# A change to a kernel

A Trainium2 kernel in raw Bass. Each change is traced through the code before it is run; then its result is given, and at the end why.

## The inputs

The reference program's inputs, by name, type and shape:

~~~text
x: float32 [1, 256, 256]
ctx_1024: float32 [1, 4096, 256]
mask_BxS2_bf1: bool [1, 4096]
L0_xattn_ln_x_g: float32 [256]
L0_xattn_ln_x_b: float32 [256]
L0_xattn_ln_l_g: float32 [256]
L0_xattn_ln_l_b: float32 [256]
L0_xattn_qn_g: float32 [64]
L0_xattn_kn_g: float32 [64]
L0_xattn_Wq: float32 [256, 1024]
L0_xattn_Wkv: float32 [256, 2048]
L0_xattn_Wout: float32 [1024, 256]
L0_xattn_bout: float32 [256]
L0_attn_Wq: float32 [256, 256]
L0_attn_bq: float32 [256]
L0_attn_Wk: float32 [256, 256]
L0_attn_bk: float32 [256]
L0_attn_Wv: float32 [256, 256]
L0_attn_bv: float32 [256]
L0_attn_Wo: float32 [256, 256]
L0_attn_bo: float32 [256]
L0_attn_Wfc: float32 [256, 256]
L0_attn_bfc: float32 [256]
L0_attn_proj: float32 [44, 16]
L0_ffn_Wg: float32 [256, 8]
L0_ffn_W1: float32 [8, 256, 1024]
L0_ffn_b1: float32 [8, 1024]
L0_ffn_W2: float32 [8, 1024, 256]
L0_ffn_b2: float32 [8, 256]
L0_ffn_Ws1: float32 [256, 1024]
L0_ffn_bs1: float32 [1024]
L0_ffn_Ws2: float32 [1024, 256]
L0_ffn_bs2: float32 [256]
~~~

## The kernel

This version passes the check below. Parts that the changes do not touch are left out, as marked.

~~~python
from contextlib import ExitStack
import concourse.bass as bass
from concourse import mybir
ALU = mybir.AluOpType
ACT = mybir.ActivationFunctionType
AX_X = mybir.AxisListType.X
F32 = mybir.dt.float32
F32R = mybir.dt.float32r
U32 = mybir.dt.uint32
P = 128
D = 256
KD = D // P
NQ = 256
QT = NQ // P
NCTX = 4096
CT = NCTX // P
NT = CT + QT
H = 16
DH = 64
INNER = H * DH
NPASS = H // 4
NU = NT // 2
STEPS = NPASS * NT
# ... lines 24 to 30 left out
PAIR = 2 * M
NPAIR = H // 2
VW = DHP + 1
FEAT_EPS = 1e-4
E = 8
# ... lines 36 to 42 left out
        self.c, self.per, self.i, self.ring = c, per, i, ring or per
# ... lines 44 to 75 left out
class ExpertWeights:
    def __init__(self, keep, sem):
        self.keep = keep
# ... lines 79 to 91 stand in the diff
    return a["L0_xattn_Wq"].rearrange("(k p) (t n) -> t p k n", p=P, t=NPASS)
def perceiver_kernel(nc, a, out):
    with ExitStack() as outer:
        def sem(name):
            return outer.enter_context(nc.semaphore(name))
        def keep(name, shape, dt=F32):
            return outer.enter_context(nc.sbuf_tensor(name, shape, dt))
        x_res = keep("x_res", [P, QT, D])
        ident = keep("ident", [P, P])
        ones = keep("ones", [P, P])
        neg_half = keep("neg_half", [P, QT * H])
        fw = PerformerWeights(lambda name, shape, dt=F32: keep("f_" + name, shape, dt), sem)
        ew = ExpertWeights(keep, sem)
        attention(nc, sem, a, x_res, ident, ones, neg_half, fw, ew)
        with ExitStack() as scope:
            ew.rest(lambda name, shape, dt=F32: scope.enter_context(nc.sbuf_tensor(name, shape, dt)))
# ... lines 108 to 113 left out
        last = nc.tensor.matmul(out, stationary(k, s), moving(k, m), start=n == 0, stop=n == len(terms) - 1)
    return last
def keep_busy(nc, out, stationary, moving, count):
    for _ in range(count):
        nc.tensor.matmul(out, stationary, moving, start=True, stop=True, skip_group_check=True)
def attention(nc, sem, a, x_res, ident, ones, neg_half, fw, ew):
    V_RING = 6
    P_RING = 4
    with ExitStack() as ctx:
        def ring(n, name, shape, dt=F32):
            return [ctx.enter_context(nc.sbuf_tensor(f"{name}{b}", shape, dt)) for b in range(n)]
        xn = ring(1, "xn", [P, NT, KD, 2, P], F32R)[0]
# ... lines 126 to 131 stand in the diff
        stats, mean_var = ring(2, "stats", [P, 2, 6]), ring(2, "mean_var", [P, 2, 2])
        var_eps, rstd, mean_off = ring(2, "var_eps", [P, 2]), ring(2, "rstd", [P, 2]), ring(2, "mean_off", [P, 1])
        z = ring(2, "z", [P, 2, D])
        affine = ring(2, "affine", [P, KD, 2, P])
        wq_raw = ring(1, "wq_raw", [P, KD, D])[0]
        wq = ring(1, "wq", [P, KD, 2, D], F32R)[0]
        q_sq, qn = ring(1, "q_sq", [P, 2 * 4, DH])[0], ring(1, "qn", [P, QT, 2, P])[0]
        q_ss, q_rms = ring(1, "q_ss", [P, 2 * 4])[0], ring(1, "q_rms", [P, 2 * 4])[0]
        q_parts = ring(2, "q_parts", [P, 2, 2, NQ], F32R)
        w_raw = ring(1, "w_raw", [P, KD, 2 * D])[0]
        w_quad = ring(2, "w_quad", [P, KD, 2, 2 * D], F32R)
# ... lines 143 to 149 left out
        probs_sum = ring(2, "probs_sum", [P, 2, 2, NQ])
        heads_out = ring(1, "heads_out", [P, 2, NQ])[0]
        inverse = ring(1, "inverse", [P, 2, NQ])[0]
        wout = ring(1, "wout", [P, 2, D])[0]
        bout = ring(1, "bout", [P, D])[0]
# ... lines 155 to 161 stand in the diff
            sem("stats_done"), sem("aggr_done"), sem("eps_done"), sem("root_done"), sem("off_done"))
        z_first, z_second, zt_done, affine_done, xn_hi, xn_lo = (
            sem("z_first"), sem("z_second"), sem("zt_done"), sem("affine_done"), sem("xn_hi"), sem("xn_lo"))
        wq_in, wq_hi, wq_lo, col_done, mask_done, bound_done = (
# ... lines 166 to 169 left out
        w_in, w_hi, w_lo = sem("w_in"), sem("w_hi"), sem("w_lo")
# ... lines 171 to 173 left out
        s_done, exp_done, sum_done, pv_done = sem("s_done"), sem("exp_done"), sem("sum_done"), sem("pv_done")
# ... lines 175 to 195 stand in the diff
            def load_rows(g):
                sp.dma_start(rows[g % 3][:], ctx_rows[g - 1]).then_inc(rows_in[g % 3], 16)
            def load_weights(g):
                for s in range(2):
                    sp.dma_start(w_raw[:, :, s * D:(s + 1) * D], wkv_view(a)[g, s]).then_inc(w_in, 16)
            def load_wout(g):
                sp.dma_start(wout[:], a["L0_xattn_Wout"][g * D:(g + 1) * D, :].rearrange("(j p) n -> p j n", p=P)).then_inc(wout_in, 16)
# ... lines 203 to 211 stand in the diff
                load_rows(g)
            load_wout(0)
# ... lines 214 to 220 left out
            sp.dma_start(ew.w1_raw[0][:], a["ffn_W1"][0].rearrange("(k p) f -> p k f", p=P)).then_inc(ew.w1_in[0], 16)
            sp.dma_start(ew.w2_raw[0][:], a["ffn_W2"][0].rearrange("(t p) n -> p t n", p=P)).then_inc(ew.w2_in[0], 16)
            sp.dma_start(ew.b1[:], a["ffn_b1"]).then_inc(ew.b1_in, 16)
# ... lines 224 to 245 stand in the diff
                    pe.wait_ge(kn_done, n - 1)
                    pe.wait_ge(v_kept, n - 1)
                part_products(nc, kv_ps[b][:].rearrange("p s n -> p (s n)"), lambda k, s: xn[:, t, k, s, :],
                              lambda k, s: w_quad[g % 2][:, k, s, :]).then_inc(kv_done, 1)
            def transpose_z(u):
                pe.wait_ge(z_first, u + 1)
# ... lines 252 to 266 stand in the diff
                for j in range(QT):
                    last = part_products(nc, q_ps(t, j), lambda k, s: xn[:, j, k, s, :], lambda k, s: wq[:, k, s, :])
                last.then_inc(q_done, 1)
            def transpose_q(t):
                pe.wait_ge(qn_done, t + 1)
                for i in range(2):
                    for j in range(QT):
                        last = nc.tensor.transpose(q_ps(t, i)[:, j * P:(j + 1) * P], qn[:, j, i, :], ident[:])
                last.then_inc(qt_done, 1)
            def transpose_k(n):
                pe.wait_ge(kn_done, n + 1)
                if n >= 2:
                    pe.wait_ge(exp_done, 2 * (n - n % 2 - 2) + 1 + n % 2)
                for j in range(2):
# ... lines 281 to 302 stand in the diff
                for j in range(2):
                    for c in range(2):
                        last = nc.tensor.matmul(o_ps[g % 2][c * DH:(c + 1) * DH, j, :], v[n % V_RING][:, j, c, :],
                                                probs[n % P_RING][:, j, c, :], start=t == 0 and j == 0,
# ... lines 307 to 352 stand in the diff
                if ended(m - 2) is not None:
                    totals(ended(m - 2))
# ... lines 355 to 366 left out
        def _(act):
            act.dma_start(wq_raw[:], wq_view(a)[0]).then_inc(wq_in, 16)
# ... lines 369 to 381 stand in the diff
                    act.wait_ge(zt_done, u - 1)
                nc.scalar.activation(z[u % 2][:, 0, :], source(u)[:, 0, :], ACT.Identity,
                                     scale=rstd[u % 2][:, 0:1], bias=mean_off[u % 2][:]).then_inc(z_first, 1)
# ... lines 385 to 394 stand in the diff
                nc.scalar.activation(xn[:, 2 * u:2 * u + 2, :, 0, :].rearrange("p i k n -> p k i n"), affine[u % 2][:], ACT.Copy).then_inc(xn_hi, 1)
            def queries_hi(t):
                act.wait_ge(wq_in, 16 * (t + 1))
                if t:
                    act.wait_ge(q_done, t)
                nc.scalar.activation(wq[:, :, 0, :], wq_raw[:], ACT.Copy).then_inc(wq_hi, 1)
            def square_q(t):
                act.wait_ge(q_done, t + 1)
                nc.scalar.activation(q_sq[:].rearrange("p h d -> p (h d)"), o_ps[t % 2][:].rearrange("p i q -> p (i q)"), ACT.Square,
                                     scale=DH ** -0.5).then_inc(q_sq_done, 1)
# ... lines 405 to 407 left out
            def square(n):
# ... lines 409 to 411 left out
                nc.scalar.activation(k_sq[n % 2][:].rearrange("p j c d -> p (j c d)"), kv_ps[n % 2][:, 0, :], ACT.Square,
                                     scale=DH ** -0.5).then_inc(sq_done, 1)
# ... lines 414 to 420 stand in the diff
                act.wait_ge(kt_done, n + 1)
                if n >= 2:
                    act.wait_ge(s_done, 2 * (n - 1))
                nc.scalar.activation(kt[n % 2][:, 0, :], kt_ps(n), ACT.Copy).then_inc(kt_hi, 1)
            def weights(n):
                if n >= P_RING:
                    act.wait_ge(pv_done, n - P_RING + 1)
                    act.wait_ge(sum_done, 2 * (n - P_RING + 1))
                for c in range(2):
# ... lines 430 to 460 stand in the diff
                for n in (e - 2, e - 1):
# ... lines 462 to 492 stand in the diff
            def link(ins):
                count[0] += 1
                ins.then_inc(own, 1)
                dve.wait_ge(own, count[0])
            def statistics(u):
                b = u % 2
                if u == 0:
# ... lines 500 to 506 stand in the diff
                dve.wait_ge(stats_done, u + 1)
# ... lines 508 to 513 left out
            def offset(u):
                b = u % 2
                dve.wait_ge(root_done, u + 1)
                if u >= 2:
                    dve.wait_ge(z_first, u - 1)
                nc.vector.scalar_tensor_tensor(mean_off[b][:], mean_var[b][:, 0, 0:1], -1.0, rstd[b][:, 0:1], ALU.mult, ALU.mult).then_inc(off_done, 1)
            def center(u):
                b = u % 2
                if u >= 2:
                    dve.wait_ge(zt_done, u - 1)
                nc.vector.tensor_scalar(z[b][:, 1, :], source(u)[:, 1, :], mean_var[b][:, 1, 0:1], rstd[b][:, 1:2],
                                        ALU.subtract, ALU.mult).then_inc(z_second, 1)
            def rest(u):
# ... lines 527 to 532 stand in the diff
            def scale_q(t):
                dve.wait_ge(q_rms_done, t + 1)
                nc.vector.scalar_tensor_tensor(qn[:].rearrange("p j i (c d) -> p (j i c) d", d=DH),
                                               q_rms[:].unsqueeze(2).to_broadcast([P, 2 * 4, DH]), 1.0 / RMS_FLOOR,
                                               o_ps[t % 2][:].rearrange("p j (h d) -> p (j h) d", d=DH), ALU.min, ALU.mult).then_inc(qn_done, 1)
            def qt_rest(t):
                dve.wait_ge(qt_hi, t + 1)
                nc.vector.scalar_tensor_tensor(q_parts[t % 2][:, :, 1, :], o_ps[t % 2][:], gqk_col[:], q_parts[t % 2][:, :, 0, :].bitcast(F32),
                                               ALU.mult, ALU.subtract).then_inc(qt_lo, 1)
            def scale_k(n):
# ... lines 543 to 546 left out
                nc.vector.scalar_tensor_tensor(kn[n % 2][:], k_rms[n % 2][:].unsqueeze(3).to_broadcast([P, 2, 2, DH]), 1.0 / RMS_FLOOR,
# ... lines 548 to 554 stand in the diff
                seen, total = tile_mask[:, t:t + 1], probs_sum[g % 2][:, :, c, :]
# ... lines 556 to 561 left out
            def mean_square(n):
                dve.wait_ge(sq_done, n + 1)
                if n >= 2:
                    dve.wait_ge(rms_done, n - 1)
                nc.vector.reduce_sum(k_ss[n % 2][:], k_sq[n % 2][:], AX_X).then_inc(ss_done, 1)
# ... lines 567 to 663 stand in the diff
            def root(n):
                pool.wait_ge(ss_done, n + 1)
                if n >= 2:
# ... lines 667 to 675 stand in the diff
                if u == 0:
                    nc.gpsimd.tensor_scalar(var_eps[u % 2][:], mean_var[u % 2][:, :, 1], 1.0 + LN_EPS, LN_EPS ** 2, ALU.mult, ALU.add).then_inc(eps_done, 1)
                else:
                    nc.gpsimd.tensor_scalar(var_eps[u % 2][:], mean_var[u % 2][:, :, 1], LN_EPS, None, ALU.add).then_inc(eps_done, 1)
                pool.wait_ge(eps_done, u + 1)
                if u >= 2:
# ... lines 682 to 690 stand in the diff
            nc.gpsimd.memset(neg_half[:], -0.5).then_inc(const_done, 1)
            nc.gpsimd.memset(ident[:], 0.0).then_inc(ident_zeroed, 1)
            pool.wait_ge(ident_zeroed, 1)
            nc.gpsimd.affine_select(out=ident[:], in_=ident[:], compare_op=ALU.not_equal, fill=1.0,
                                    base=0, pattern=[[-1, P]], channel_multiplier=1).then_inc(ident_done, 1)
# ... lines 696 to 706 stand in the diff
            nc.gpsimd.memset(fw.proj_bd[:], 0.0).then_inc(fw.blocks_zeroed, 1)
            nc.gpsimd.memset(fw.diag_bd[:], 0.5 * DHP ** -0.5).then_inc(fw.blocks_started, 1)
            nc.gpsimd.memset(fw.pair_mask[:], 1.0).then_inc(fw.blocks_started, 1)
            for m in range(STEPS // 2):
# ... lines 711 to 727 stand in the diff
                        nc.gpsimd.affine_select(out=tile[:], in_=tile[:], compare_op=ALU.is_ge, fill=0.0, base=0,
                                                pattern=pattern, channel_multiplier=1).then_inc(fw.blocks_half, 1)
# ... lines 730 to 734 left out
        last = nc.vector.bn_stats(stats[:, j, :], src[:, j, :])
# ... lines 736 to 738 left out
        last = nc.vector.bn_aggr(mean_var[:, j, :], stats[:, j, :])
# ... lines 740 to 744 left out
        last = nc.vector.tensor_scalar(dst[:, j, :], src[:, j, :], mean_var[:, j, 0:1], rstd[:, j:j + 1],
                                       ALU.subtract, ALU.mult)
    return last
def performer(nc, sem, a, x_res, ident, ones, neg_half, fw, ew):
# ... lines 749 to 751 left out
    with ExitStack() as ctx:
        def sb(name, shape, dt=F32):
            return ctx.enter_context(nc.sbuf_tensor("f_" + name, shape, dt))
# ... lines 755 to 769 left out
        inverse = sb("inverse", [P, KD, NQ])
        o_t, h_t = sb("o_t", [P, KD, NQ]), sb("h_t", [P, KD, NQ])
        ps = ctx.enter_context(nc.psum_tensor("f_ps", [P, 8, 512], F32))
# ... lines 773 to 783 left out
        sums_done, o_done, inverse_done, ot_kept = sem("f_sums_done"), sem("f_o_done"), sem("f_inverse_done"), sem("f_ot_kept")
# ... lines 785 to 801 left out
        def _(sp):
# ... lines 803 to 805 left out
        def _(pool):
# ... lines 807 to 811 left out
            nc.gpsimd.tensor_tensor(ew.w1_first[:, :, 1, :], ew.w1_raw[0][:], ew.w1_first[:, :, 0, :].bitcast(F32),
# ... lines 813 to 818 stand in the diff
                keep_busy(nc, ps[:, bank, 0:D], ident[:], w["Wq"][:, 0, :], count)
# ... lines 820 to 1032 left out
def experts(nc, sem, a, x_res, ident, neg_half, ew):
# ... lines 1034 to 1037 left out
    with ExitStack() as ctx:
        def sb(name, shape, dt=F32):
            return ctx.enter_context(nc.sbuf_tensor("e_" + name, shape, dt))
# ... lines 1041 to 1050 left out
        zp = sb("zp", [P, KD, 2, NQ], F32R)
        logit_top, neg_top = sb("logit_top", [P, QT, 8]), sb("neg_top", [P, QT])
        gate_exp, gate_sum, gate_inv = sb("gate_exp", [P, QT, E]), sb("gate_sum", [P, QT]), sb("gate_inv", [P, QT])
# ... lines 1054 to 1060 stand in the diff
        act_f = sb("act_f", [P, FT, NQ])
        act_p = sb("act_p", [P, 2, FT, NQ], F32R)
        h_ps = ctx.enter_context(nc.psum_tensor("e_h_ps", [P, FT, NQ], F32))
        y_ps = [ctx.enter_context(nc.psum_tensor(f"e_y_ps{b}", [P, QT, D], F32)) for b in range(2)]
        gate_ps = ctx.enter_context(nc.psum_tensor("e_gate_ps", [P, 512], F32))
# ... lines 1066 to 1072 stand in the diff
            sem("e_zp_hi"), sem("e_zp_done"), sem("e_logits_done"), sem("e_neg_done"), sem("e_gate_exp_done"))
        share_done, share_t_done, share_t_kept, bias_done = (
# ... lines 1075 to 1079 left out
        def _(sp):
            sp.dma_start(wg[:], a["L0_ffn_Wg"].rearrange("(k p) e -> p k e", p=P)).then_inc(wg_in, 16)
            sp.dma_start(b2[:], a["ffn_b2"]).then_inc(b2_in, 16)
            def load(t):
                e = bass.ds(t.n, 1)
                sp.wait_ge(w1_lo, t.n - 1)
                sp.dma_start(w1_raw[t.slot][:], a["ffn_W1"][e].rearrange("e (k p) f -> p (e k) f", p=P)).then_inc(w1_in[t.slot], 16)
                sp.wait_ge(w2_lo, t.n - 1)
                sp.dma_start(w2_raw[t.slot][:], a["ffn_W2"][e].rearrange("e (t p) n -> p (e t) n", p=P)).then_inc(w2_in[t.slot], 16)
# ... lines 1089 to 1095 stand in the diff
                pool.wait_ge(w1_hi, t.n + 1)
                nc.gpsimd.tensor_tensor(w1[t.slot][:, :, 1, :], w1_raw[t.slot][:], w1[t.slot][:, :, 0, :].bitcast(F32),
                                        ALU.subtract).then_inc(w1_lo, 1)
# ... lines 1099 to 1106 left out
        def _(pe):
# ... lines 1108 to 1200 left out
        def _(dve):
            row_norm(nc, dve, own, eps_done, root_done, x_res, z, stats, mean_var, var_eps, rstd).then_inc(z_done, 1)
            count = [NORM_LINKS]
            def link(ins):
                count[0] += 1
                ins.then_inc(own, 1)
                dve.wait_ge(own, count[0])
# ... lines 1208 to 1219 left out
            def add(t):
# ... lines 1221 to 1235 left out
            nc.vector.tensor_tensor(zp[:, :, 1, :], zt[:], zp[:, :, 0, :].bitcast(F32), ALU.subtract).then_inc(zp_done, 1)
            dve.wait_ge(logits_done, 1)
# ... lines 1238 to 1245 stand in the diff
                link(nc.vector.tensor_scalar(gate[:, j, :], gate_exp[:, j, :], gate_inv[:, j:j + 1], None, ALU.mult))
                link(nc.vector.max(best[:, j, :], gate[:, j, :]))
# ... lines 1248 to 1270 left out
def store_result(nc, sem, out, x_res):
    with ExitStack() as ctx:
# ... lines 1273 to 1275 left out
        def _(sp):
# ... lines 1277 to 1300 left out
~~~

## The check

Each version is built for the chip and then run in the instruction-level simulator with its race detector on. The run must end, and the outputs must be finite and agree with the reference within bounds. A version can fail by a data race, a semaphore race, a deadlock, NaN or inf, wrong values, a read of memory that it has not written, or a refusal by the build. The simulator fills memory that was never written with NaN and refuses most reads of bytes that still belong to an earlier tile. The race detector takes semaphore waits and drains, with what follows from them, as order. Queue order serves between TensorE's matmuls and transposes, except in the row-tile case below; on another engine it does not order a compute instruction's write after an earlier compute instruction's read, whatever the distance. It also counts as data races, when nothing orders them, two engines on one PSUM bank and 32-partition quadrant, reads included; two matmuls from different row tiles of one tiling mode into one bank and quadrant; and two Pool instructions in which different Q7 cores both read or both write the same 16 partitions, the cores being counted from each operand's start partition. A wait on an engine's compute instruction covers its earlier compute instructions. Most reads of SBUF or PSUM bytes last written under another tensor's name are refused, padding included.

## Change 1, to the kernel above

~~~diff
--- before.py
+++ after.py
@@ -79,13 +79,14 @@
         self.w1_raw, self.w2_raw = [keep("w1_raw0", [P, KD, F])], [keep("w2_raw0", [P, FT, D])]
         self.b1 = keep("b1", [P, E + 1, FT])
         self.w1_in, self.w2_in = [sem(f"w1_in{b}") for b in range(2)], [sem(f"w2_in{b}") for b in range(2)]
-        self.b1_in = sem("b1_in")
+        self.b1_in, self.numbered = sem("b1_in"), sem("numbered")
         self.w1_hi, self.w1_lo, self.w2_hi, self.w2_lo = sem("w1_hi"), sem("w1_lo"), sem("w2_hi"), sem("w2_lo")
     def rest(self, stay):
         self.w1_raw.append(stay("w1_raw1", [P, KD, F]))
         self.w2_raw.append(stay("w2_raw1", [P, FT, D]))
         self.w1_first = stay("w1_first", [P, KD, 2, F], F32R)
         self.w2_first = stay("w2_first", [P, FT, 2, D], F32R)
+        self.number = stay("number", [P, E], mybir.dt.int32)
 def wkv_view(a):
     return a["L0_xattn_Wkv"].rearrange("(k p) (s g n) -> g s p k n", p=P, s=2, g=NPASS)
 def wq_view(a):
@@ -126,6 +127,7 @@
         tile_mask, mask_raw = ring(1, "tile_mask", [P, NT])[0], ring(1, "mask_raw", [P, CT], mybir.dt.uint8)[0]
         minus_bound, bound = ring(1, "minus_bound", [P, 1])[0], ring(1, "bound", [P, DH + 2])[0]
         gains = ring(1, "gains", [P, 2, 2, KD])[0]
+        unread = ring(1, "unread", [P, 1])[0]
         gq, gqk = ring(1, "gq", [P, 2, DH])[0], ring(1, "gqk", [P, DH])[0]
         gq_col, gqk_col = ring(1, "gq_col", [P, 2])[0], ring(1, "gqk_col", [P, 1])[0]
         rows = ring(3, "rows", [P, GT, D])
@@ -155,7 +157,8 @@
         kv_ps = [ctx.enter_context(nc.psum_tensor(f"kv_ps{b}", [P, 2, D], F32)) for b in range(2)]
         s_ps = [[ctx.enter_context(nc.psum_tensor(f"s_ps{h}{c}", [P, 2, NQ], F32)) for c in range(2)] for h in range(2)]
         o_ps = [ctx.enter_context(nc.psum_tensor(f"o_ps{b}", [P, 2, NQ], F32)) for b in range(2)]
-        x_in, gains_in, gq_in, mask_in = sem("x_in"), sem("gains_in"), sem("gq_in"), sem("mask_in")
+        x_in, gains_in, gains_x_in, gq_in, mask_in = sem("x_in"), sem("gains_in"), sem("gains_x_in"), sem("gq_in"), sem("mask_in")
+        rows_first = sem("rows_first")
         rows_in = [sem(f"rows_in{b}") for b in range(3)]
         ident_zeroed, const_done, ident_done, own = sem("ident_zeroed"), sem("const_done"), sem("ident_done"), sem("a_own")
         stats_done, aggr_done, eps_done, root_done, off_done = (
@@ -175,21 +178,40 @@
         kept_done, totals_done, inverse_done, out_kept, y_done, y_added = (
             sem("kept_done"), sem("totals_done"), sem("inverse_done"), sem("out_kept"), sem("y_done"), sem("y_added"))
         block = ctx.enter_context(nc.Block())
+        ahead, plan = 6, []
+        for u in range(NU):
+            if u >= ahead and (u - ahead) % 2 == 0:
+                plan.append((1, (u - ahead) // 2))
+            plan.append((0, u))
+        taken = sum(g for g, _ in plan)
+        plan += [(1, u) for u in range(taken, NU)] + [(g, u) for g in range(2, NPASS) for u in range(NU)]
+        place = {step: m for m, step in enumerate(plan)}
+        unit_of = {place[0, u] - 3: u for u in range(3, NU)}
         def exists(n):
             return 0 <= n < STEPS
+        def step(n):
+            g, u = plan[n // 2]
+            return g, 2 * u + n % 2
+        def last_step(g):
+            return 2 * place[g, NU - 1] + 1
         def source(u):
             return x_res[:] if u == 0 else rows[(u + 1) // 2 % 3][:, (u + 1) % 2 * 2:(u + 1) % 2 * 2 + 2, :]
-        def zt_ps(k):
-            return o_ps[1][:, k, :]
+        def zt_ps(u, k):
+            return (o_ps[1] if u <= 4 else s_ps[1][0])[:, k, :]
         def q_ps(t, i):
             return o_ps[t % 2][:, i, :]
+        def totals_ps(g):
+            return o_ps[g % 2] if g < NPASS - 1 else s_ps[1][0]
+        def y_ps(g):
+            return o_ps[g % 2] if g < NPASS - 1 else s_ps[1][1]
         def kt_ps(n):
             return s_ps[0][n % 2][:].rearrange("p i q -> p (i q)")[:, 0:2 * P]
         def ended(m):
-            g = (m + 1) // NU - 1
-            return g if 0 <= g < NPASS and (g + 1) * NU - 1 == m else None
+            return plan[m][0] if 0 <= m < len(plan) and plan[m][1] == NU - 1 else None
         def query_pair(t, stage):
-            return (NU - 3 if t == 1 else (t - 1) * NU + 9) + stage
+            return (2, 2 * NU - 4, 2 * NU + 9)[t - 1] + stage
+        def weights_pair(g):
+            return (2, max(place[0, NU - 1] + 3, NU + 6), 2 * NU + 12)[g - 1]
         @block.sync
         def _(sp):
             ctx_rows = a["ctx_1024"].rearrange("o (g j p) d -> g p (o j) d", p=P, j=GT)
@@ -203,9 +225,22 @@
             def load_queries(t):
                 sp.dma_start(wq_raw[:], wq_view(a)[t]).then_inc(wq_in, 16)
             sp.dma_start(x_res[:], a["x"].rearrange("o (j p) d -> p (o j) d", p=P)).then_inc(x_in, 16)
-            for g in range(1, 4):
+            sp.dma_start(rows[1][:, 0:2, :], ctx_rows[0][:, 0:2, :]).then_inc(rows_first, 16)
+            with nc.allow_non_contiguous_dma(reason="a vector onto partitions"):
+                for n, name in enumerate(("ln_l_g", "ln_l_b")):
+                    sp.dma_start(gains[:, 0, n, :], a["L0_xattn_" + name].rearrange("(k p) -> p k", p=P)).then_inc(gains_in, 16)
+                sp.dma_start(rows[1][:, 2:4, :], ctx_rows[0][:, 2:4, :]).then_inc(rows_in[1], 16)
+                for n, name in enumerate(("qn_g", "kn_g")):
+                    for c in range(2):
+                        sp.dma_start(gq_col[c * DH:(c + 1) * DH, n:n + 1], a["L0_xattn_" + name].rearrange("(p o) -> p o", o=1)).then_inc(gq_in, 16)
+                    sp.dma_start(gq[:, n, :], a["L0_xattn_" + name].partition_broadcast(P)).then_inc(gq_in, 16)
+            for g in range(2, 4):
                 load_rows(g)
             sp.dma_start(bout[:], a["L0_xattn_bout"].partition_broadcast(P)).then_inc(bout_in, 16)
+            sp.wait_ge(wq_lo, 1)
+            load_queries(1)
+            sp.wait_ge(w_lo, KD)
+            load_weights(1)
             for g in range(4, NG + 1):
                 sp.wait_ge(z_first, 2 * (g - 3) + 1)
                 sp.wait_ge(z_second, 2 * (g - 3) + 1)
@@ -224,22 +259,21 @@
             sp.wait_ge(fw.blocks_zeroed, 1)
             for h in range(H // KD):
                 sp.dma_start(fw.proj_bd[DHP * h:DHP * (h + 1), h, :], a["L0_attn_proj"]).then_inc(fw.proj_in, 16)
-            for g in range(1, NPASS):
+            for g in range(2, NPASS):
                 sp.wait_ge(wq_lo, g)
                 load_queries(g)
-                sp.wait_ge(w_lo, g)
+                sp.wait_ge(w_lo, KD * g)
                 load_weights(g)
-                if g >= 2:
-                    sp.wait_ge(y_done, g - 1)
-                    load_wout(g - 1)
+                sp.wait_ge(y_done, g - 1)
+                load_wout(g - 1)
             sp.wait_ge(y_done, NPASS - 1)
             load_wout(NPASS - 1)
         @block.tensor
         def _(pe):
             def project(n):
-                g, t, b = n // NT, n % NT, n % 2
+                (g, t), b = step(n), n % 2
                 if t == 0:
-                    pe.wait_ge(w_lo, g + 1)
+                    pe.wait_ge(w_lo, KD * (g + 1))
                 if g == 0:
                     pe.wait_ge(xn_lo, t // 2 + 1)
                 if n >= 2:
@@ -252,15 +286,17 @@
                 pe.wait_ge(z_second, u + 1)
                 if u:
                     pe.wait_ge(affine_done, u)
+                if u >= 5:
+                    pe.wait_ge(exp_done, 2 * (2 * (place[0, u] - 3) - 1) + 1)
                 for k in range(KD):
                     for i in range(2):
-                        last = nc.tensor.transpose(zt_ps(k)[:, i * P:(i + 1) * P], z[u % 2][:, i, k * P:(k + 1) * P], ident[:])
+                        last = nc.tensor.transpose(zt_ps(u, k)[:, i * P:(i + 1) * P], z[u % 2][:, i, k * P:(k + 1) * P], ident[:])
                 last.then_inc(zt_done, 1)
             def project_q(t):
                 if t == 0:
                     pe.wait_ge(xn_lo, 1)
                 elif t == 1:
-                    pe.wait_ge(affine_done, NU)
+                    pe.wait_ge(affine_done, 5)
                 else:
                     pe.wait_ge(y_added, t - 1)
                 pe.wait_ge(wq_lo, t + 1)
@@ -281,22 +317,24 @@
                     last = nc.tensor.transpose(kt_ps(n)[:, j * P:(j + 1) * P], kn[n % 2][:, j].rearrange("p c d -> p (c d)"), ident[:])
                 last.then_inc(kt_done, 1)
             def scores(n):
-                g, b = n // NT, n % 2
+                (g, t), b = step(n), n % 2
                 pe.wait_ge(kt_lo, n - n % 2 + 2)
-                if n % NT == 0:
+                if t == 0:
                     pe.wait_ge(qt_lo, g + 1)
                 if n >= 2:
                     pe.wait_ge(exp_done, 2 * (n - 1))
+                if b and unit_of.get(n // 2, 0) >= 5:
+                    pe.wait_ge(affine_done, unit_of[n // 2] + 1)
                 for j in range(2):
-                    for t, (s, m) in enumerate(((0, 0), (0, 1), (1, 0))):
+                    for term, (s, m) in enumerate(((0, 0), (0, 1), (1, 0))):
                         for c in range(2):
                             half = slice(c * DH, (c + 1) * DH)
                             last = nc.tensor.matmul(s_ps[b][c][:, j, :], kt[b][half, s, j * P:(j + 1) * P],
-                                                    q_parts[g % 2][half, j, m, :], start=t == 0, stop=t == 2)
-                            if j == 1 and t == 2:
+                                                    q_parts[g % 2][half, j, m, :], start=term == 0, stop=term == 2)
+                            if j == 1 and term == 2:
                                 last.then_inc(s_done, 1)
             def weight_v(n):
-                g, t = n // NT, n % NT
+                g, t = step(n)
                 if t == 0:
                     pe.wait_ge(qt_lo, g + 1)
                 pe.wait_ge(exp_done, 2 * n + 2)
@@ -307,46 +345,53 @@
                                                 stop=t == NT - 1 and j == 1, skip_group_check=True)
                 last.then_inc(pv_done, 1)
             def totals(g):
-                pe.wait_ge(sum_done, 2 * (g + 1) * NT)
-                pe.wait_ge(kept_done, g + 1)
+                pe.wait_ge(sum_done, 2 * (last_step(g) + 1))
+                if g < NPASS - 1:
+                    pe.wait_ge(kept_done, g + 1)
                 for j in range(2):
                     for c in range(2):
-                        last = nc.tensor.matmul(o_ps[g % 2][c * DH:(c + 1) * DH, j, :], ones[:, 0:DH], probs_sum[g % 2][:, j, c, :],
+                        last = nc.tensor.matmul(totals_ps(g)[c * DH:(c + 1) * DH, j, :], ones[:, 0:DH], probs_sum[g % 2][:, j, c, :],
                                                 start=True, stop=True)
                 last.then_inc(totals_done, 1)
             def project_out(g):
                 pe.wait_ge(wout_in, 16 * (g + 1))
-                pe.wait_ge(out_kept, 2 * (g + 1))
-                for i in range(QT):
-                    for j in range(2):
-                        last = nc.tensor.matmul(o_ps[g % 2][:, i, :], heads_out[:, j, i * P:(i + 1) * P], wout[:, j, :],
-                                                start=j == 0, stop=j == 1)
+                if g < NPASS - 1:
+                    pe.wait_ge(out_kept, 4 * (g + 1))
+                for j in range(2):
+                    for i in range(QT):
+                        pe.wait_ge(out_kept, 4 * g + 2 * j + i + 1)
+                        last = nc.tensor.matmul(y_ps(g)[:, i, :], heads_out[:, j, i * P:(i + 1) * P], wout[:, j, :],
+                                                start=i == 0 and j == 0, stop=j == 1, skip_group_check=True)
                 last.then_inc(y_done, 1)
             pe.wait_ge(ident_done, 1)
+            keep_busy(nc, s_ps[1][1][:, 0, 0:P], ident[:], ident[:], 14)
             transpose_z(0)
+            keep_busy(nc, s_ps[1][1][:, 0, 0:P], ident[:], ident[:], 12)
+            project_q(0)
             transpose_z(1)
-            project_q(0)
             project(0)
             project(1)
+            transpose_q(0)
             transpose_z(2)
-            transpose_q(0)
+            transpose_k(0)
+            transpose_k(1)
             for m in range(STEPS // 2 + 1):
                 e = 2 * m
                 for n in (e + 2, e + 3):
                     if exists(n):
                         project(n)
-                if ended(m - 6) is not None:
-                    project_out(ended(m - 6))
+                if ended(m - 7) is not None:
+                    project_out(ended(m - 7))
                 for n in (e, e + 1):
-                    if exists(n):
+                    if m and exists(n):
                         transpose_k(n)
                 for t in range(1, NPASS):
                     if m == query_pair(t, 0):
                         project_q(t)
-                    if m == query_pair(t, 1):
+                    if m == query_pair(t, 2):
                         transpose_q(t)
-                if m + 3 < NU:
-                    transpose_z(m + 3)
+                if m in unit_of:
+                    transpose_z(unit_of[m])
                 for n in (e - 2, e - 1):
                     if exists(n):
                         weight_v(n)
@@ -369,13 +414,11 @@
             for s in range(2):
                 act.dma_start(w_raw[:, :, s * D:(s + 1) * D], wkv_view(a)[0, s]).then_inc(w_in, 16)
             with nc.allow_non_contiguous_dma(reason="a vector onto partitions"):
-                for n, name in enumerate(("ln_l_g", "ln_l_b", "ln_x_g", "ln_x_b")):
-                    act.dma_start(gains[:, n // 2, n % 2, :], a["L0_xattn_" + name].rearrange("(k p) -> p k", p=P)).then_inc(gains_in, 16)
-                for n, name in enumerate(("qn_g", "kn_g")):
-                    act.dma_start(gq[:, n, :], a["L0_xattn_" + name].partition_broadcast(P)).then_inc(gq_in, 16)
-                    for c in range(2):
-                        act.dma_start(gq_col[c * DH:(c + 1) * DH, n:n + 1], a["L0_xattn_" + name].rearrange("(p o) -> p o", o=1)).then_inc(gq_in, 16)
+                for n, name in enumerate(("ln_x_g", "ln_x_b")):
+                    act.dma_start(gains[:, 1, n, :], a["L0_xattn_" + name].rearrange("(k p) -> p k", p=P)).then_inc(gains_x_in, 16)
             act.dma_start(mask_raw[:], a["mask_BxS2_bf1"]).then_inc(mask_in, 16)
+            act.wait_ge(const_done, 1)
+            nc.scalar.activation(unread[:], neg_half[:, 0:1], ACT.Exp)
             def center(u):
                 act.wait_ge(off_done, u + 1)
                 if u >= 2:
@@ -385,10 +428,14 @@
             def gain(u):
                 which = 0 if u == 0 else 1
                 act.wait_ge(zt_done, u + 1)
+                if u == 0:
+                    act.wait_ge(gains_in, 32)
+                if u == 1:
+                    act.wait_ge(gains_x_in, 32)
                 if u >= 2:
                     act.wait_ge(xn_lo, u - 1)
                 for k in range(KD):
-                    last = nc.scalar.activation(affine[u % 2][:, k].rearrange("p i n -> p (i n)"), zt_ps(k), ACT.Identity,
+                    last = nc.scalar.activation(affine[u % 2][:, k].rearrange("p i n -> p (i n)"), zt_ps(u, k), ACT.Identity,
                                                 scale=gains[:, which, 0, k:k + 1], bias=gains[:, which, 1, k:k + 1])
                 last.then_inc(affine_done, 1)
                 act.wait_ge(affine_done, u + 1)
@@ -414,7 +461,7 @@
             def keep_v(n):
                 if n >= V_RING:
                     act.wait_ge(pv_done, n - V_RING + 1)
-                t = n % NT
+                _, t = step(n)
                 nc.scalar.activation(v[n % V_RING][:].rearrange("p j c d -> p (j c d)"), kv_ps[n % 2][:, 1, :],
                                      ACT.Copy, scale=tile_mask[:, t:t + 1]).then_inc(v_kept, 1)
             def keep_kt(n):
@@ -430,31 +477,32 @@
                     act.wait_ge(s_done, 2 * n + 1 + c)
                     nc.scalar.activation(probs[n % P_RING][:, :, c, :], s_ps[n % 2][c][:], ACT.Exp, bias=minus_bound[:]).then_inc(exp_done, 1)
             def keep_sums(g):
-                act.wait_ge(pv_done, (g + 1) * NT)
+                act.wait_ge(pv_done, last_step(g) + 1)
                 if g:
                     act.wait_ge(y_done, g)
                 nc.scalar.activation(heads_out[:], o_ps[g % 2][:], ACT.Copy).then_inc(kept_done, 1)
             def weights_hi(g):
                 act.wait_ge(w_in, 32 * (g + 1))
                 nc.scalar.activation(w_quad[g % 2][:, :, 0, :], w_raw[:], ACT.Copy).then_inc(w_hi, 1)
-            act.wait_ge(gains_in, 64)
             center(0)
+            queries_hi(0)
+            gain(0)
             weights_hi(0)
             center(1)
-            gain(0)
-            queries_hi(0)
+            square_q(0)
             gain(1)
-            center(2)
-            square_q(0)
             square(0)
             act.wait_ge(mask_done, 1)
             keep_v(0)
             square(1)
             keep_v(1)
-            gain(2)
+            center(2)
             act.wait_ge(col_done, 1)
             keep_qt(0)
             center(3)
+            keep_kt(0)
+            keep_kt(1)
+            gain(2)
             act.wait_ge(bound_done, 1)
             for m in range(STEPS // 2 + 1):
                 e = 2 * m
@@ -462,31 +510,30 @@
                     if exists(n):
                         weights(n)
                 for t in range(1, NPASS):
-                    if m == query_pair(t, 2):
+                    if m == query_pair(t, 3):
                         keep_qt(t)
                 if ended(m - 2) is not None:
                     keep_sums(ended(m - 2))
                 if exists(e + 2):
                     square(e + 2)
                 for n in (e, e + 1):
-                    if exists(n):
+                    if m and exists(n):
                         keep_kt(n)
+                if m in unit_of:
+                    gain(unit_of[m])
                 if exists(e + 2):
                     keep_v(e + 2)
                     square(e + 3)
                     keep_v(e + 3)
-                if m + 3 < NU:
-                    gain(m + 3)
-                if m + 4 < NU:
-                    center(m + 4)
+                if m + 1 in unit_of:
+                    center(unit_of[m + 1])
                 for t in range(1, NPASS):
-                    if m == query_pair(t, -3):
+                    if m == query_pair(t, -2):
                         queries_hi(t)
                     if m == query_pair(t, 0):
                         square_q(t)
-                if m % NU == NU - 6 and m // NU < NPASS - 1:
-                    weights_hi(m // NU + 1)
-            keep_sums(NPASS - 1)
+                    if m == weights_pair(t):
+                        weights_hi(t)
         @block.vector
         def _(dve):
             count = [0]
@@ -500,7 +547,10 @@
                     dve.wait_ge(x_in, 16)
                 else:
                     g = (u + 1) // 2
-                    dve.wait_ge(rows_in[g % 3], 16 * ((g - 1) // 3 + 1))
+                    if u == 1:
+                        dve.wait_ge(rows_first, 16)
+                    else:
+                        dve.wait_ge(rows_in[g % 3], 16 * ((g - 1) // 3 + 1))
                 for i in range(2):
                     last = nc.vector.bn_stats(stats[b][:, i, :], source(u)[:, i, :])
                 last.then_inc(stats_done, 1)
@@ -527,6 +577,13 @@
                 dve.wait_ge(xn_hi, u + 1)
                 tiles = xn[:, 2 * u:2 * u + 2].rearrange("p i k s n -> p k i s n")
                 nc.vector.tensor_tensor(tiles[:, :, :, 1, :], affine[u % 2][:], tiles[:, :, :, 0, :].bitcast(F32), ALU.subtract).then_inc(xn_lo, 1)
+            def queries_lo(t):
+                dve.wait_ge(wq_hi, t + 1)
+                nc.vector.tensor_tensor(wq[:, :, 1, :], wq_raw[:], wq[:, :, 0, :].bitcast(F32), ALU.subtract).then_inc(wq_lo, 1)
+            def weights_lo(g, k):
+                dve.wait_ge(w_hi, g + 1)
+                nc.vector.tensor_tensor(w_quad[g % 2][:, k, 1, :], w_raw[:, k, :], w_quad[g % 2][:, k, 0, :].bitcast(F32),
+                                        ALU.subtract).then_inc(w_lo, 1)
             def mean_square_q(t):
                 dve.wait_ge(q_sq_done, t + 1)
                 nc.vector.reduce_sum(q_ss[:], q_sq[:], AX_X).then_inc(q_ss_done, 1)
@@ -548,7 +605,7 @@
                                                kv_ps[n % 2][:, 0, :].rearrange("p (j c d) -> p j c d", j=2, d=DH),
                                                ALU.min, ALU.mult).then_inc(kn_done, 1)
             def add_weights(n, c):
-                g, t = n // NT, n % NT
+                g, t = step(n)
                 dve.wait_ge(exp_done, 2 * n + 1 + c)
                 if n:
                     dve.wait_ge(sum_done, 2 * n + c - 1)
@@ -567,97 +624,112 @@
             def kt_rest(n):
                 dve.wait_ge(kt_hi, n + 1)
                 nc.vector.tensor_tensor(kt[n % 2][:, 1, :], kt_ps(n), kt[n % 2][:, 0, :].bitcast(F32), ALU.subtract).then_inc(kt_lo, 1)
-            def normalise(g, j):
+            def normalise(g, part):
+                j, half = part // 2, slice(part % 2 * P, (part % 2 + 1) * P)
                 dve.wait_ge(totals_done, g + 1)
                 if g:
-                    dve.wait_ge(out_kept, 2 * g)
-                nc.vector.reciprocal(inverse[:, j, :], o_ps[g % 2][:, j, :]).then_inc(inverse_done, 1)
-                dve.wait_ge(inverse_done, 2 * g + j + 1)
-                nc.vector.tensor_tensor(heads_out[:, j, :], heads_out[:, j, :], inverse[:, j, :], ALU.mult).then_inc(out_kept, 1)
+                    dve.wait_ge(out_kept, 4 * g)
+                if g == NPASS - 1:
+                    dve.wait_ge(pv_done, STEPS)
+                    dve.wait_ge(y_done, g)
+                sums = heads_out if g < NPASS - 1 else o_ps[g % 2]
+                nc.vector.reciprocal(inverse[:, j, half], totals_ps(g)[:, j, half]).then_inc(inverse_done, 1)
+                dve.wait_ge(inverse_done, 4 * g + part + 1)
+                nc.vector.tensor_tensor(heads_out[:, j, half], sums[:, j, half], inverse[:, j, half], ALU.mult).then_inc(out_kept, 1)
             def add_out(g):
                 dve.wait_ge(y_done, g + 1)
                 if g:
                     dve.wait_ge(y_added, g)
-                nc.vector.tensor_tensor(x_res[:], x_res[:], o_ps[g % 2][:], ALU.add).then_inc(y_added, 1)
+                nc.vector.tensor_tensor(x_res[:], x_res[:], y_ps(g)[:], ALU.add).then_inc(y_added, 1)
             statistics(0)
             offset(0)
             center(0)
+            queries_lo(0)
             statistics(1)
             offset(1)
+            rest(0)
             center(1)
+            weights_lo(0, 1)
             statistics(2)
-            rest(0)
-            offset(2)
-            center(2)
+            mean_square_q(0)
             dve.wait_ge(gq_in, 16 * 6)
             nc.vector.scalar_tensor_tensor(gqk_col[:], gq_col[:, 0:1], DH ** -0.5, gq_col[:, 1:2], ALU.mult, ALU.mult).then_inc(col_done, 1)
             link(nc.vector.scalar_tensor_tensor(gqk[:], gq[:, 0, :], DH ** -0.5, gq[:, 1, :], ALU.mult, ALU.mult))
             nc.vector.memset(tile_mask[:, 0:QT], 1.0)
             dve.wait_ge(mask_in, 16)
             nc.vector.tensor_copy(tile_mask[:, QT:NT], mask_raw[:]).then_inc(mask_done, 1)
+            mean_square(0)
             rest(1)
-            mean_square_q(0)
-            statistics(3)
-            mean_square(0)
             scale_q(0)
+            offset(2)
+            center(2)
             mean_square(1)
             link(nc.vector.scalar_tensor_tensor(bound[:, 0:DH], gqk[:], -1.0, gqk[:], ALU.mult, ALU.max))
             scale_k(0)
             link(nc.vector.reduce_max(bound[:, DH:DH + 1], bound[:, 0:DH], AX_X))
             scale_k(1)
+            statistics(3)
+            qt_rest(0)
             link(nc.vector.tensor_scalar(bound[:, DH + 1:DH + 2], bound[:, DH:DH + 1], float(DH), -EXP_ROOM, ALU.mult, ALU.add))
             offset(3)
             center(3)
             nc.vector.tensor_scalar(minus_bound[:], bound[:, DH + 1:DH + 2], 0.0, -1.0, ALU.max, ALU.mult).then_inc(bound_done, 1)
-            qt_rest(0)
+            kt_rest(0)
+            kt_rest(1)
             dve.wait_ge(mask_done, 1)
             for m in range(STEPS // 2 + 1):
                 e = 2 * m
-                for t in range(1, NPASS):
-                    if m == query_pair(t, 1):
-                        scale_q(t)
-                    if m == query_pair(t, 2):
-                        qt_rest(t)
                 if exists(e - 2):
                     add_weights(e - 2, 0)
-                if m + 2 < NU:
-                    rest(m + 2)
+                if m - 1 in unit_of:
+                    rest(unit_of[m - 1])
                 if exists(e - 2):
                     add_weights(e - 2, 1)
                     add_weights(e - 1, 0)
                 if exists(e + 2):
                     mean_square(e + 2)
+                if m == 0:
+                    rest(2)
                 for n in (e, e + 1):
-                    if exists(n):
+                    if m and exists(n):
                         kt_rest(n)
-                if m + 4 < NU:
-                    statistics(m + 4)
+                if m + 1 in unit_of:
+                    statistics(unit_of[m + 1])
                 if exists(e - 2):
                     add_weights(e - 1, 1)
                 if exists(e + 2):
                     scale_k(e + 2)
                     mean_square(e + 3)
-                if m + 4 < NU:
-                    offset(m + 4)
-                    center(m + 4)
+                if m + 1 in unit_of:
+                    offset(unit_of[m + 1])
+                    center(unit_of[m + 1])
                 if exists(e + 2):
                     scale_k(e + 3)
                 for t in range(1, NPASS):
+                    if m == query_pair(t, -1):
+                        queries_lo(t)
                     if m == query_pair(t, 0):
                         mean_square_q(t)
+                    if m == query_pair(t, 1):
+                        scale_q(t)
+                    if m == query_pair(t, 3):
+                        qt_rest(t)
+                    for k in range(KD):
+                        if m == weights_pair(t) + 1 + k:
+                            weights_lo(t, k)
                 if m == 2:
                     dve.wait_ge(bout_in, 16)
                     dve.wait_ge(z_first, 1)
                     dve.wait_ge(z_second, 1)
                     nc.vector.tensor_tensor(x_res[:], x_res[:], bout[:].unsqueeze(1).to_broadcast([P, QT, D]), ALU.add).then_inc(bout_added, 1)
                     dve.wait_ge(bout_added, 1)
-                for j in range(2):
-                    if ended(m - 3 - j) is not None:
-                        normalise(ended(m - 3 - j), j)
-                if ended(m - 6) is not None:
-                    add_out(ended(m - 6))
-            for j in range(2):
-                normalise(NPASS - 1, j)
+                for part in range(4):
+                    if ended(m - 3 - part) is not None:
+                        normalise(ended(m - 3 - part), part)
+                if ended(m - 7) is not None:
+                    add_out(ended(m - 7))
+            for part in range(4):
+                normalise(NPASS - 1, part)
             add_out(NPASS - 1)
         @block.gpsimd
         def _(pool):
@@ -667,9 +739,9 @@
                     pool.wait_ge(kn_done, n - 1)
                 nc.gpsimd.tensor_tensor(k_rms[n % 2][:].rearrange("p i c -> p (i c)"), k_ss[n % 2][:].rearrange("p i c -> p (i c)"),
                                         neg_half[:, 0:4], ALU.pow).then_inc(rms_done, 1)
-            def weights_lo(g):
+            def weights_lo(g, k):
                 pool.wait_ge(w_hi, g + 1)
-                nc.gpsimd.tensor_tensor(w_quad[g % 2][:, :, 1, :], w_raw[:], w_quad[g % 2][:, :, 0, :].bitcast(F32),
+                nc.gpsimd.tensor_tensor(w_quad[g % 2][:, k, 1, :], w_raw[:, k, :], w_quad[g % 2][:, k, 0, :].bitcast(F32),
                                         ALU.subtract).then_inc(w_lo, 1)
             def root_of(u):
                 pool.wait_ge(aggr_done, u + 1)
@@ -682,9 +754,6 @@
                     pool.wait_ge(z_first, u - 1)
                     pool.wait_ge(z_second, u - 1)
                 nc.gpsimd.tensor_tensor(rstd[u % 2][:], var_eps[u % 2][:], neg_half[:, 0:2], ALU.pow).then_inc(root_done, 1)
-            def queries_lo(t):
-                pool.wait_ge(wq_hi, t + 1)
-                nc.gpsimd.tensor_tensor(wq[:, :, 1, :], wq_raw[:], wq[:, :, 0, :].bitcast(F32), ALU.subtract).then_inc(wq_lo, 1)
             def root_q(t):
                 pool.wait_ge(q_ss_done, t + 1)
                 nc.gpsimd.tensor_tensor(q_rms[:], q_ss[:], neg_half[:, 0:8], ALU.pow).then_inc(q_rms_done, 1)
@@ -696,11 +765,10 @@
             pool.wait_ge(const_done, 1)
             root_of(0)
             root_of(1)
-            weights_lo(0)
-            queries_lo(0)
+            weights_lo(0, 0)
             root_of(2)
+            root_q(0)
             nc.gpsimd.memset(ones[:], 1.0).then_inc(const_done, 1)
-            root_q(0)
             root(0)
             root(1)
             root_of(3)
@@ -711,17 +779,13 @@
                 e = 2 * m
                 if exists(e + 2):
                     root(e + 2)
-                if m + 4 < NU:
-                    root_of(m + 4)
+                if m + 1 in unit_of:
+                    root_of(unit_of[m + 1])
                 if exists(e + 2):
                     root(e + 3)
                 for t in range(1, NPASS):
-                    if m == query_pair(t, -2):
-                        queries_lo(t)
                     if m == query_pair(t, 0):
                         root_q(t)
-                if m % NU == NU - 5 and m // NU < NPASS - 1:
-                    weights_lo(m // NU + 1)
                 if m == 10:
                     pool.wait_ge(fw.blocks_started, 2)
                     for k, (tile, pattern, rows_of) in enumerate(((fw.diag_bd, [[-DHP, H // KD]], DHP), (fw.pair_mask, [[-M, 2], [0, VW]], M))):
@@ -813,6 +877,7 @@
                                     ALU.subtract).then_inc(ew.w1_lo, 1)
             pool.wait_ge(key_top, 1)
             nc.gpsimd.partition_all_reduce(top_key[:, 1, :], top_key[:, 0, :], P, bass.bass_isa.ReduceOp.max).then_inc(key_top_all, 1)
+            nc.gpsimd.iota(ew.number[:], [[1, E]], base=0, channel_multiplier=0).then_inc(ew.numbered, 1)
         @block.tensor
         def _(pe):
             def busy(bank, count):
@@ -1054,7 +1119,7 @@
         gate = sb("gate", [P, QT, E])
         best, best_at = sb("best", [P, QT, 8]), sb("best_at", [P, QT, 8], U32)
         best_f, two = sb("best_f", [P, QT, 2]), sb("two", [P, QT, 4])
-        number, number_f = sb("number", [P, E], mybir.dt.int32), sb("number_f", [P, E])
+        number_f = sb("number_f", [P, E])
         picked = sb("picked", [P, QT, 2, E])
         share = sb("share", [P, QT, E1])
         share_t = sb("share_t", [E1, NQ])
@@ -1066,7 +1131,6 @@
         bias_ps = ctx.enter_context(nc.psum_tensor("e_bias_ps", [P, QT, D], F32))
         w1_in, w2_in, w1_hi, w1_lo, w2_hi, w2_lo = ew.w1_in, ew.w2_in, ew.w1_hi, ew.w1_lo, ew.w2_hi, ew.w2_lo
         b1_kept, b2_in, wg_in = sem("e_b1_kept"), sem("e_b2_in"), sem("e_wg_in")
-        numbered = sem("e_numbered")
         own, eps_done, root_done, z_done, zt_done, zt_kept = (
             sem("e_own"), sem("e_eps_done"), sem("e_root_done"), sem("e_z_done"), sem("e_zt_done"), sem("e_zt_kept"))
         zp_hi, zp_done, logits_done, neg_done, gate_exp_done = (
@@ -1089,7 +1153,6 @@
             run(sp, load, 2, E1, 2)
         @block.gpsimd
         def _(pool):
-            nc.gpsimd.iota(number[:], [[1, E]], base=0, channel_multiplier=0).then_inc(numbered, 1)
             pool.wait_ge(eps_done, 1)
             nc.gpsimd.tensor_tensor(rstd[:], var_eps[:], neg_half[:, 0:QT], ALU.pow).then_inc(root_done, 1)
             def lo1(t):
@@ -1238,8 +1301,8 @@
             for j in range(QT):
                 link(nc.vector.max(logit_top[:, j, :], gate_ps[:, j * E:(j + 1) * E]))
             nc.vector.tensor_scalar_mul(neg_top[:], logit_top[:, :, 0], -1.0).then_inc(neg_done, 1)
-            dve.wait_ge(numbered, 1)
-            link(nc.vector.tensor_copy(number_f[:], number[:]))
+            dve.wait_ge(ew.numbered, 1)
+            link(nc.vector.tensor_copy(number_f[:], ew.number[:]))
             dve.wait_ge(gate_exp_done, 1)
             link(nc.vector.reciprocal(gate_inv[:], gate_sum[:]))
             for j in range(QT):
~~~

### Trace

1. Hunks, in order.
- `ExpertWeights`: gains `numbered` and `number` (32 bytes per partition).
- attention buffers: `unread` [P,1]. Semaphores: `gains_x_in`, `rows_first`.
- `plan`, `step`, `last_step`, `unit_of`: passes 0 and 1 interleaved. `zt_ps`, `totals_ps`, `y_ps` move some PSUM uses to `s_ps[1][0]` and `s_ps[1][1]`.
- sync: split first row load, gains and gq loads, early `load_queries(1)` and `load_weights(1)`, `w_lo` counted by `KD`.
- tensor: new waits, prologue, `project_out` order, busy matmuls.
- scalar: dummy Exp, new order, last `keep_sums` removed.
- vector: `queries_lo`, half of the first `weights_lo`, quarter-wise `normalise`.
- gpsimd: `weights_lo(0, 0)` only, `queries_lo` removed.
- performer and experts: `iota` moved.

2. Plan by hand: NU = 17, NPASS = 4, 68 pairs. Places of pass 0: units 0-5 at 0-5, then 6→7, 7→8, 8→10, 9→11, 10→13, 11→14, 12→16, 13→17, 14→19, 15→20, 16→22. Pass 1: units 0-5 at 6, 9, 12, 15, 18, 21, then units 6-16 at 23-33. Passes 2 and 3 take 34-50 and 51-67. `unit_of` is {0:3, 1:4, 2:5, 4:6, 5:7, 7:8, 8:9, 10:10, 11:11, 13:12, 14:13, 16:14, 17:15, 19:16}. `ended` hits m = 22, 33, 50, 67. `last_step` gives 45, 67, 101, 135.

3. Is each unit ready when projected? A unit at pair p has statistics and centre at p-4, transpose and gain at p-3, `rest` on Vector at p-2, and PE projects it at p-1 under `pe.wait_ge(xn_lo, t // 2 + 1)`. Unit 3: gain m=0, rest m=1, project m=2. Unit 2 gets its rest from `if m == 0: rest(2)`, and project at m=1 waits for xn_lo 3. Unit 16: rest m=20, project m=21. Pass 1 units 0-5 are read later than the same units of pass 0. Closed.

4. Prologue deadlock? Vector `queries_lo(0)` needs wq_hi 1, which Scalar gives after `center(0)`. `rest(0)` needs `gain(0)`, with zt_done 1 and gains_in 32 (two SP loads). PE `project_q(0)` then has xn_lo 1 and wq_lo 1. Vector `mean_square_q(0)` needs `square_q(0)`, before `gain(1)`. `transpose_z(1)` needs z_second 2, given before it. `project(0)` needs w_lo 2, from Pool `weights_lo(0, 0)` and Vector `weights_lo(0, 1)`, both after w_hi 1. `scale_q(0)` needs Pool `root_q(0)` behind `root_of(2)`, whose aggr_done 3 comes from `statistics(2)` ahead on Vector. `transpose_q(0)` precedes `transpose_z(2)`, whose z_first 3 comes from `center(2)` ahead of `keep_qt(0)`. `kt_rest(0)` needs `keep_kt(0)`, behind `center(3)`: off_done 4 comes before `kt_rest(0)` on Vector. `gain(2)` needs zt_done 3. No cycle.

5. Can different increments meet w_lo? For pass 0 two engines add one each and every waiter asks for 2. The third increment needs w_hi 2, hence w_in 64, hence SP's load behind `sp.wait_ge(w_lo, KD)`. So 2 means exactly both. `w_in` and `wq_in` also get their second loads only behind w_lo 2 and wq_lo 1. `rows_first` separates the two halves of rows[1]; rows_in[1] gets its second 16 only after z_first 3. gq_in receives six increments, 96. No race.

6. Weight buffers. weights_pair is 2, 25, 46. `weights_hi(2)` at m=25 overwrites `w_quad[0]`, last read by PE at m=21 for pair 22. `weights_hi` has no direct wait there, but Scalar has already waited for exp inputs of pair 24, via s_done on later PE work, and a wait covers earlier PE instructions. Vector follows through w_hi. Pass 2 projects at m=33, with lo at 26 and 27; pass 3 projects at m=50, with lo at 47 and 48; pass 1 projects at m=5, with lo at 3 and 4. SP loads for 2 wait w_lo 4; those for 3 follow y_done 1 (m=29), before m=41 and 46. Closed.

7. Does `o_ps[1]` collide? `transpose_z` uses it for units 0-4, the last at m=1. `project_q(1)` at m=2 waits `affine_done` 5, so gain(4) has read it. `scale_q` is at 3, `transpose_q` at 4, `keep_qt` and `qt_rest` at 5. `weight_v` of pair 6 at m=7 waits qt_lo 2 before its start matmul. Both accumulators then live in separate banks. Pass 2 queries at m=30 in `o_ps[0]` wait y_added 1 (m=29). Pass 3 at m=43 in `o_ps[1]` waits y_added 2 (m=40).

8. Unit 5 onward in `s_ps[1][0]`: for m = place-3 the wait is `exp_done` 2(2m-1)+1, exactly the exp of step 2m-1, c=0, the last reader of that bank. For unit 5, m=2, it is 7. Scalar issues those exps at the head of iteration m, before `gain`. Scores of step 2m+1 wait `affine_done` unit+1, and that is the read of the bank. Scalar needs nothing from those scores before the gain. Closed without a cycle.

9. `q_parts[0]` rewritten by `keep_qt(2)` at m=33: its own wait is left out, but Scalar's exps of pair 32 at the head of m=33 already waited s_done past pair 22, the last pass 0 scores. `add_weights` needs its previous same-c sum: for index k the wait is k-1, covering k-2 and all older ones, so interleaving is safe.

10. Endings. For pass 0: `keep_sums` at 24 waits pv_done 46; totals waits sum_done 92 and kept_done 1; normalise at 25-28; `project_out` and `add_out` at 29. Pass 1: 35, 36-39, 40, with heads_out free by y_done 1. Pass 2: 52, 53-56, 57.

11. Pass 3: totals go to `s_ps[1][0]`, after sum_done 272, whose adds follow all exps. Vector waits totals_done 4, pv_done 136 and y_done 3, then reads the sums from `o_ps[1]`. The multiply has one PSUM input, allowed by the Trainium skill's page "PSUM — Partial Sum Buffer". heads_out is overwritten only after y_done 3.

12. Is `project_out`'s single start enough? The same page says a start clears the bits of the whole bank on the written quadrants. Order is (j0,i0) start, (j0,i1) overwrites with clear bits, then j=1 adds to both. Columns i*256 are disjoint. Waits 4g+2j+i+1 match part = 2j+i. `y_ps(3)` in `s_ps[1][1]` was last read by exps ordered already.

13. Busy matmuls write `s_ps[1][1]` after ident_done. Scores of step 1 follow kt_lo 2, which covers earlier PE work across row tiles. The dummy Exp reads neg_half after const_done 1; Pool itself waits for that value before `ones`, so no other increment can give it. Nobody reads `unread`.

14. `ew.number` is allocated before the performer, written by iota there, and read in experts after `ew.numbered` 1. This Pool iota only writes, from partition 0 like the Pool operands before it, and has no clash. Sizes grow by tens of bytes.

15. No fault remains. The riskiest new access is the transpose of units 5-16 into `s_ps[1][0]`, closed by the `exp_done` wait before it and by `pe.wait_ge(affine_done, unit_of[n // 2] + 1)` after it. The forecast is that the version passes, with some doubt left for lines not printed.

Verdict before the run: it passes the check (chance of passing: 88 in 100).

### Result

The version passed the check.

## Why change 1 passed

A near version failed with a data race:

~~~text
PsumBankConflict: PSUM bank conflict (core 0): PE WRITE(o_ps0) and the earlier DVE READ(o_ps0) both use PSUM bank 6, partitions 0-31, and nothing orders them: the earlier instruction is DVE instruction #438 and engine PE is only synchronized with DVE instructions through #437.
Prior Instruction I-7966 : DVE Reciprocal wait:S[totals_done]>=1 out=[dt.float32@inverse0_set+384:[[512, 128], [1, 128]]] in=[dt.float32@o_ps0_set+384:[[512, 128], [1, 128]]]  update:S[inverse_done]++1
[cut]
~~~

From that version to this one:

~~~diff
--- before.py
+++ after.py
@@ -356,4 +356,6 @@
             def project_out(g):
                 pe.wait_ge(wout_in, 16 * (g + 1))
+                if g < NPASS - 1:
+                    pe.wait_ge(out_kept, 4 * (g + 1))
                 for j in range(2):
                     for i in range(QT):
~~~

The easiest place to break was the end of passes 0 to 2. There `totals_ps(g)` and `y_ps(g)` are both `o_ps[g % 2]`. Vector reads the totals out of that bank in four reciprocals, while PE now starts `project_out` quarter by quarter. The wait `pe.wait_ge(out_kept, 4 * g + 2 * j + i + 1)` covers Vector's work only through the part whose `heads_out` quarter is used as an operand: the first matmul needs just part 0. The added `pe.wait_ge(out_kept, 4 * (g + 1))` makes all four parts finish before the first write.

The near version lacks that wait. Its message names the reciprocal at `inverse0_set+384`, and 384 = 256 + 128, so j = 1, second half, part 3. It waits on `totals_done` 1, so this is pass 0, with part 3 issued at m = 28. "Only synchronized with DVE instructions through #437" likely comes from `kn_done` 60 in `project(61)`, met just before `project_out(0)` at m = 29. The `scale_k(59)` behind it stands directly before that reciprocal. Which matmul wrote is not printed.

The rule is in the check and the message: two engines on one bank and quadrant need an order. The PSUM page says the same of the chip. Pass 3 skips the wait because its `y_ps` is `s_ps[1][1]`, while its sums are in `o_ps[1]` and its totals in `s_ps[1][0]`.

The trace in hindsight. The forecast was right. The reasons have a gap at the place the near run exposes. Step 10 lists "normalise at 25-28" and "`project_out` and `add_out` at 29", but issue places give no order between engines. Step 12 checks the start flag and that the waits "match part = 2j+i", which settles `heads_out` and not the bank. Neither quotes `4 * (g + 1)`. Step 15 ranks the `s_ps[1][0]` transposes as riskiest; steps 8 and 15 close those soundly. Step 9 says that the wait of `keep_qt` is left out and argues from the s_done waits instead. The pass settles the doubt over unprinted lines for the simulator only.

To carry over. When a wait for a whole result is split into waits per part, check separately whether the old wait also kept the consumer's output off a PSUM bank that the producer was still reading.
